# Scratch destination of the Pool spacing instructions in the final expert-output gather

A Trainium2 kernel in raw Bass, reviewed for correctness before it was run.

## The reference

~~~python
import numpy as np
import jax
import jax.numpy as jnp
def _softmax(x, axis=-1):
    return jax.nn.softmax(x, axis=axis)
def _gelu(x):
    return jax.nn.gelu(x, approximate=True)
def _silu(x):
    return jax.nn.silu(x)
def _sigmoid(x):
    return jax.nn.sigmoid(x)
def _layernorm(x, axis=-1, eps=1e-05):
    m = jnp.mean(x, axis=axis, keepdims=True)
    v = jnp.var(x, axis=axis, keepdims=True)
    return (x - m) / jnp.sqrt(v + eps)
def _scatter_add(tgt, idx, src, axis=0):
    return tgt.at[idx].add(src)
def _segment_sum(src, seg, n):
    return jax.ops.segment_sum(src, seg, n)
kernel_name = 'mk_seq_postln_d2_jaxref_r4_d4237e'
def setup_inputs(seed: int=0):
    np.random.seed(seed)
    _w = jnp.asarray
    def _L0_attn_setup():
        import jax, jax.numpy as jnp
        import numpy as np
        import math
        B, N, D, H, G = (4, 512, 256, 16, 512)
        HD = D // H
        MAX_SEQ = 512
        STRIDE = (G - 1) / max(MAX_SEQ - 1, 1)
        def _forward(x, Wqkvg, bqkvg, wave_frequency, wave_damping, wave_phase, field_coupling, Wout, bout):
            b, n, d = x.shape
            qkvg = x @ Wqkvg.T + bqkvg
            q, k, v, gate_raw = jnp.split(qkvg, 4, axis=-1)
            to_heads = lambda t: t.reshape(b, n, H, HD).transpose(0, 2, 1, 3)
            q, k, v = (to_heads(q), to_heads(k), to_heads(v))
            seq_pos = jnp.arange(n, dtype=jnp.float32)
            field_pos = jnp.clip(seq_pos * STRIDE, 0.0, G - 2)
            idx_lo = jnp.clip(field_pos.astype(jnp.int32), 0, G - 2)
            idx_hi = idx_lo + 1
            frac = jnp.clip(field_pos - idx_lo.astype(jnp.float32), 0.0, 1.0)
            w_lo = (1.0 - frac)[None, None, :, None]
            w_hi = frac[None, None, :, None]
            q_feat = jax.nn.elu(q) + 1.0
            k_feat = jax.nn.elu(k) + 1.0
            deposit = k_feat * v
            field = jnp.zeros((b, H, G, HD), deposit.dtype)
            field = field.at[:, :, idx_lo, :].add(deposit * w_lo)
            field = field.at[:, :, idx_hi, :].add(deposit * w_hi)
            t = jnp.arange(G, dtype=jnp.float32)
            alpha = jax.nn.softplus(wave_damping)[:, None]
            omega = wave_frequency[:, None]
            phi = wave_phase[:, None]
            kernels = jnp.exp(-alpha * t[None, :]) * jnp.cos(omega * t[None, :] + phi)
            kernels = kernels / jnp.clip(jnp.sum(jnp.abs(kernels), axis=1, keepdims=True), 1e-08)
            kernel_fft = jnp.fft.rfft(kernels, n=2 * G, axis=-1)
            field_fft = jnp.fft.rfft(field, n=2 * G, axis=2)
            convolved = jnp.fft.irfft(field_fft * kernel_fft[None, :, :, None], n=2 * G, axis=2)[:, :, :G, :]
            coupling = jax.nn.softmax(field_coupling, axis=-1)
            field_c = jnp.einsum('ij,bjgd->bigd', coupling, convolved)
            gathered = field_c[:, :, idx_lo, :] * w_lo + field_c[:, :, idx_hi, :] * w_hi
            wave_output = q_feat * gathered
            gate = jax.nn.sigmoid(gate_raw).reshape(b, n, H, HD).transpose(0, 2, 1, 3)
            output = (wave_output * gate).transpose(0, 2, 1, 3).reshape(b, n, d)
            return output @ Wout.T + bout
        key = jax.random.key(seed)
        ks = jax.random.split(key, 5)
        x = jax.random.normal(ks[0], (B, N, D), jnp.float32)
        Wqkvg = jax.random.normal(ks[1], (4 * D, D), jnp.float32) * 0.02
        Wqkvg = Wqkvg.at[3 * D:].set(0.0)
        bqkvg = jnp.concatenate([jnp.zeros(3 * D, jnp.float32), jnp.full((D,), 2.0, jnp.float32)])
        wave_frequency = jnp.linspace(0.3, 4.0, H, dtype=jnp.float32)
        wave_damping = jnp.linspace(-3.0, 0.5, H, dtype=jnp.float32)
        wave_phase = jnp.linspace(0.0, math.pi, H, dtype=jnp.float32)
        field_coupling = jnp.eye(H, dtype=jnp.float32) + jax.random.normal(ks[2], (H, H), jnp.float32) * 0.01
        Wout = jax.random.normal(ks[3], (D, D), jnp.float32) * 0.02
        bout = jnp.zeros(D, jnp.float32)
        return dict(x=x, Wqkvg=Wqkvg, bqkvg=bqkvg, wave_frequency=wave_frequency, wave_damping=wave_damping, wave_phase=wave_phase, field_coupling=field_coupling, Wout=Wout, bout=bout)
    _L0_attn_in = _L0_attn_setup()
    def _L0_ffn_setup():
        import jax, jax.numpy as jnp
        import numpy as np
        BLOCK = 16
        _GRID = jnp.array([0.0, 0.5, 1.0, 1.5, 2.0, 3.0, 4.0, 6.0], dtype=jnp.float32)
        _MID = jnp.array([0.25, 0.75, 1.25, 1.75, 2.5, 3.5, 5.0], dtype=jnp.float32)
        def fp4_quant_dequant(x):
            shape = x.shape
            xb = x.reshape(shape[:-1] + (shape[-1] // BLOCK, BLOCK))
            scale = jnp.max(jnp.abs(xb), axis=-1, keepdims=True) / 6.0
            scale = jnp.maximum(scale, jnp.float32(1e-12))
            xn = xb / scale
            idx = jnp.searchsorted(_MID, jnp.abs(xn))
            q = _GRID[idx] * jnp.sign(xn) * scale
            return q.reshape(shape)
        def fp4_linear(x, w):
            xq = fp4_quant_dequant(x)
            wq = fp4_quant_dequant(w)
            return jnp.einsum('bsk,nk->bsn', xq, wq)
        key = jax.random.key(seed)
        k1, k2, k3, k4 = jax.random.split(key, 4)
        H, I = (256, 704)
        x = jax.random.normal(k1, (4, 1024, H), dtype=jnp.float32)
        w_gate = jax.random.normal(k2, (I, H), dtype=jnp.float32) * 0.02
        w_up = jax.random.normal(k3, (I, H), dtype=jnp.float32) * 0.02
        w_down = jax.random.normal(k4, (H, I), dtype=jnp.float32) * 0.02
        return {'x': x, 'w_gate': w_gate, 'w_up': w_up, 'w_down': w_down}
    _L0_ffn_in = _L0_ffn_setup()
    def _L1_attn_setup():
        import jax, jax.numpy as jnp
        import numpy as np
        B, N, DIM_IN, DIM_INNER, DIM_OUT, WINDOW = (4, 1024, 256, 256, 256, 128)
        key = jax.random.key(seed)
        k1, k2, k3, k4 = jax.random.split(key, 4)
        x = jax.random.normal(k1, (B, N, DIM_IN), dtype=jnp.float32)
        w_qkv = jax.random.normal(k2, (DIM_IN, 3 * DIM_INNER), dtype=jnp.float32) / np.sqrt(DIM_IN)
        w_out = jax.random.normal(k3, (DIM_INNER, DIM_OUT), dtype=jnp.float32) / np.sqrt(DIM_INNER)
        b_out = jax.random.normal(k4, (DIM_OUT,), dtype=jnp.float32) * 0.01
        return {'x': x, 'w_qkv': w_qkv, 'w_out': w_out, 'b_out': b_out}
    _L1_attn_in = _L1_attn_setup()
    def _L1_ffn_setup():
        import jax, jax.numpy as jnp
        import numpy as np
        TOP_K = 2
        EPS = 1e-20
        key = jax.random.key(seed)
        ks = jax.random.split(key, 8)
        B, S, H, E, D = (4, 512, 256, 8, 512)
        s = 0.02
        return {'x': jax.random.normal(ks[0], (B, S, H), dtype=jnp.float32), 'Wr': jax.random.normal(ks[1], (H, E), dtype=jnp.float32) * s, 'Wg': jax.random.normal(ks[2], (E, H, D), dtype=jnp.float32) * s, 'Wu': jax.random.normal(ks[3], (E, H, D), dtype=jnp.float32) * s, 'Wd': jax.random.normal(ks[4], (E, D, H), dtype=jnp.float32) * s, 'Sg': jax.random.normal(ks[5], (H, D), dtype=jnp.float32) * s, 'Su': jax.random.normal(ks[6], (H, D), dtype=jnp.float32) * s, 'Sd': jax.random.normal(ks[7], (D, H), dtype=jnp.float32) * s}
    _L1_ffn_in = _L1_ffn_setup()
    _d = {'L0_attn_x': _L0_attn_in['x'], 'L0_attn_Wqkvg': _L0_attn_in['Wqkvg'], 'L0_attn_bqkvg': _L0_attn_in['bqkvg'], 'L0_attn_wave_frequency': _L0_attn_in['wave_frequency'], 'L0_attn_wave_damping': _L0_attn_in['wave_damping'], 'L0_attn_wave_phase': _L0_attn_in['wave_phase'], 'L0_attn_field_coupling': _L0_attn_in['field_coupling'], 'L0_attn_Wout': _L0_attn_in['Wout'], 'L0_attn_bout': _L0_attn_in['bout'], 'L0_ffn_w_gate': _L0_ffn_in['w_gate'], 'L0_ffn_w_up': _L0_ffn_in['w_up'], 'L0_ffn_w_down': _L0_ffn_in['w_down'], 'L1_attn_w_qkv': _L1_attn_in['w_qkv'], 'L1_attn_w_out': _L1_attn_in['w_out'], 'L1_attn_b_out': _L1_attn_in['b_out'], 'L1_ffn_Wr': _L1_ffn_in['Wr'], 'L1_ffn_Wg': _L1_ffn_in['Wg'], 'L1_ffn_Wu': _L1_ffn_in['Wu'], 'L1_ffn_Wd': _L1_ffn_in['Wd'], 'L1_ffn_Sg': _L1_ffn_in['Sg'], 'L1_ffn_Su': _L1_ffn_in['Su'], 'L1_ffn_Sd': _L1_ffn_in['Sd']}
    _x0 = _d['L0_attn_x']
    _d['L0_attn_x'] = jax.random.normal(jax.random.fold_in(jax.random.key(seed), 1), (4, 1024, 256), dtype=_x0.dtype)
    del _x0
    return _d
def reference(L0_attn_x, L0_attn_Wqkvg, L0_attn_bqkvg, L0_attn_wave_frequency, L0_attn_wave_damping, L0_attn_wave_phase, L0_attn_field_coupling, L0_attn_Wout, L0_attn_bout, L0_ffn_w_gate, L0_ffn_w_up, L0_ffn_w_down, L1_attn_w_qkv, L1_attn_w_out, L1_attn_b_out, L1_ffn_Wr, L1_ffn_Wg, L1_ffn_Wu, L1_ffn_Wd, L1_ffn_Sg, L1_ffn_Su, L1_ffn_Sd):
    def _L0_attn_ref(x, Wqkvg, bqkvg, wave_frequency, wave_damping, wave_phase, field_coupling, Wout, bout):
        import jax, jax.numpy as jnp
        import numpy as np
        import math
        B, N, D, H, G = (4, 512, 256, 16, 512)
        HD = D // H
        MAX_SEQ = 512
        STRIDE = (G - 1) / max(MAX_SEQ - 1, 1)
        def _forward(x, Wqkvg, bqkvg, wave_frequency, wave_damping, wave_phase, field_coupling, Wout, bout):
            b, n, d = x.shape
            qkvg = x @ Wqkvg.T + bqkvg
            q, k, v, gate_raw = jnp.split(qkvg, 4, axis=-1)
            to_heads = lambda t: t.reshape(b, n, H, HD).transpose(0, 2, 1, 3)
            q, k, v = (to_heads(q), to_heads(k), to_heads(v))
            seq_pos = jnp.arange(n, dtype=jnp.float32)
            field_pos = jnp.clip(seq_pos * STRIDE, 0.0, G - 2)
            idx_lo = jnp.clip(field_pos.astype(jnp.int32), 0, G - 2)
            idx_hi = idx_lo + 1
            frac = jnp.clip(field_pos - idx_lo.astype(jnp.float32), 0.0, 1.0)
            w_lo = (1.0 - frac)[None, None, :, None]
            w_hi = frac[None, None, :, None]
            q_feat = jax.nn.elu(q) + 1.0
            k_feat = jax.nn.elu(k) + 1.0
            deposit = k_feat * v
            field = jnp.zeros((b, H, G, HD), deposit.dtype)
            field = field.at[:, :, idx_lo, :].add(deposit * w_lo)
            field = field.at[:, :, idx_hi, :].add(deposit * w_hi)
            t = jnp.arange(G, dtype=jnp.float32)
            alpha = jax.nn.softplus(wave_damping)[:, None]
            omega = wave_frequency[:, None]
            phi = wave_phase[:, None]
            kernels = jnp.exp(-alpha * t[None, :]) * jnp.cos(omega * t[None, :] + phi)
            kernels = kernels / jnp.clip(jnp.sum(jnp.abs(kernels), axis=1, keepdims=True), 1e-08)
            kernel_fft = jnp.fft.rfft(kernels, n=2 * G, axis=-1)
            field_fft = jnp.fft.rfft(field, n=2 * G, axis=2)
            convolved = jnp.fft.irfft(field_fft * kernel_fft[None, :, :, None], n=2 * G, axis=2)[:, :, :G, :]
            coupling = jax.nn.softmax(field_coupling, axis=-1)
            field_c = jnp.einsum('ij,bjgd->bigd', coupling, convolved)
            gathered = field_c[:, :, idx_lo, :] * w_lo + field_c[:, :, idx_hi, :] * w_hi
            wave_output = q_feat * gathered
            gate = jax.nn.sigmoid(gate_raw).reshape(b, n, H, HD).transpose(0, 2, 1, 3)
            output = (wave_output * gate).transpose(0, 2, 1, 3).reshape(b, n, d)
            return output @ Wout.T + bout
        return _forward(x, Wqkvg, bqkvg, wave_frequency, wave_damping, wave_phase, field_coupling, Wout, bout)
    def _L0_ffn_ref(x, w_gate, w_up, w_down):
        import jax, jax.numpy as jnp
        import numpy as np
        BLOCK = 16
        _GRID = jnp.array([0.0, 0.5, 1.0, 1.5, 2.0, 3.0, 4.0, 6.0], dtype=jnp.float32)
        _MID = jnp.array([0.25, 0.75, 1.25, 1.75, 2.5, 3.5, 5.0], dtype=jnp.float32)
        def fp4_quant_dequant(x):
            shape = x.shape
            xb = x.reshape(shape[:-1] + (shape[-1] // BLOCK, BLOCK))
            scale = jnp.max(jnp.abs(xb), axis=-1, keepdims=True) / 6.0
            scale = jnp.maximum(scale, jnp.float32(1e-12))
            xn = xb / scale
            idx = jnp.searchsorted(_MID, jnp.abs(xn))
            q = _GRID[idx] * jnp.sign(xn) * scale
            return q.reshape(shape)
        def fp4_linear(x, w):
            xq = fp4_quant_dequant(x)
            wq = fp4_quant_dequant(w)
            return jnp.einsum('bsk,nk->bsn', xq, wq)
        gate = fp4_linear(x, w_gate)
        y = fp4_linear(x, w_up)
        h = jax.nn.silu(gate) * y
        return fp4_linear(h, w_down)
    def _L1_attn_ref(x, w_qkv, w_out, b_out):
        import jax, jax.numpy as jnp
        import numpy as np
        B, N, DIM_IN, DIM_INNER, DIM_OUT, WINDOW = (4, 1024, 256, 256, 256, 128)
        b, n, _ = x.shape
        w = WINDOW
        scale = DIM_INNER ** (-0.5)
        qkv = jnp.einsum('bnd,de->bne', x, w_qkv)
        q, k, v = jnp.split(qkv, 3, axis=-1)
        nw = n // w
        win = lambda t: t.reshape(b, nw, w, DIM_INNER)
        q, k, v = (win(q), win(k), win(v))
        kp = jnp.pad(k, ((0, 0), (1, 0), (0, 0), (0, 0)))
        k2 = jnp.concatenate([kp[:, :-1], kp[:, 1:]], axis=2)
        v2 = k2
        sim = jnp.einsum('bwid,bwjd->bwij', q, k2) * scale
        i, j = (w, 2 * w)
        mask = jnp.triu(jnp.ones((i, j), dtype=bool), j - i + 1)
        mask_value = -jnp.finfo(sim.dtype).max
        sim = jnp.where(mask[None, None], mask_value, sim)
        attn = jax.nn.softmax(sim, axis=-1)
        out = jnp.einsum('bwij,bwjd->bwid', attn, v2)
        out = out.reshape(b, n, DIM_INNER)[:, :n]
        return jnp.einsum('bnd,de->bne', out, w_out) + b_out
    def _L1_ffn_ref(x, Wr, Wg, Wu, Wd, Sg, Su, Sd):
        import jax, jax.numpy as jnp
        import numpy as np
        TOP_K = 2
        EPS = 1e-20
        B, S, H = x.shape
        T = B * S
        xt = x.reshape(T, H)
        scores = jax.nn.softmax(xt @ Wr, axis=-1)
        topk_w, topk_idx = jax.lax.top_k(scores, TOP_K)
        topk_w = topk_w / (topk_w.sum(axis=-1, keepdims=True) + EPS)
        g = jax.nn.silu(jnp.einsum('th,ehd->etd', xt, Wg))
        u = jnp.einsum('th,ehd->etd', xt, Wu)
        out_all = jnp.einsum('etd,edh->eth', g * u, Wd)
        tok = jnp.arange(T)[:, None]
        gathered = out_all[topk_idx, tok, :]
        out = jnp.sum(gathered * topk_w[..., None], axis=1).reshape(B, S, H)
        shared = jax.nn.silu(x @ Sg) * (x @ Su) @ Sd
        return out + shared
    x = L0_attn_x
    x = _layernorm(x + _L0_attn_ref(x, L0_attn_Wqkvg, L0_attn_bqkvg, L0_attn_wave_frequency, L0_attn_wave_damping, L0_attn_wave_phase, L0_attn_field_coupling, L0_attn_Wout, L0_attn_bout), axis=-1)
    x = _layernorm(x + _L0_ffn_ref(x, L0_ffn_w_gate, L0_ffn_w_up, L0_ffn_w_down), axis=-1)
    x = _layernorm(x + _L1_attn_ref(x, L1_attn_w_qkv, L1_attn_w_out, L1_attn_b_out), axis=-1)
    x = _layernorm(x + _L1_ffn_ref(x, L1_ffn_Wr, L1_ffn_Wg, L1_ffn_Wu, L1_ffn_Wd, L1_ffn_Sg, L1_ffn_Su, L1_ffn_Sd), axis=-1)
    return x
_drawn_inputs = setup_inputs
def setup_inputs(seed=0):
    import zlib
    import numpy as np
    out = dict(_drawn_inputs(seed))
    spreads = {'L0_attn_bout': (0.0, 0.1)}
    factors = {'L1_attn_b_out': 6.247,
     'L1_ffn_Wr': 3.867,
     'L1_ffn_Wg': 3.368,
     'L1_ffn_Wu': 3.339,
     'L1_ffn_Wd': 3.336,
     'L1_ffn_Sg': 3.046,
     'L1_ffn_Su': 3.006,
     'L1_ffn_Sd': 3.026}
    for name, (base, spread) in spreads.items():
        noise = np.random.default_rng([zlib.crc32(name.encode()), seed]).standard_normal(out[name].shape)
        drawn = base * np.exp(spread * noise) if base else spread * noise
        out[name] = jnp.asarray(drawn.astype(out[name].dtype))
    for name, factor in factors.items():
        out[name] = (out[name] * factor).astype(out[name].dtype)
    return out
~~~

## The kernel before

This version failed with a data race:

~~~text
RaceCondition: Single-core race (core 0)
WRITE(pause_217) without proper synchronization with prior op WRITE(pause_217) which is Pool instruction #326, but this WRITE is only synchronized with Pool instructions through #324.
Prior Instruction I-2338 :  PL TensorTensor out=[dt.float32@pause_217_set:[[128, 128], [1, 64]]] in=[dt.float32@zrow_54_set:[[256, 128], [1, 64]], dt.float32@zrow_54_set:[[256, 128], [1, 64]]] op=AluOpType.add 
Current Instruction I-2346 :  PL TensorTensor out=[dt.float32@pause_217_set:[[128, 128], [1, 64]]] in=[dt.float32@zrow_54_set:[[256, 128], [1, 64]], dt.float32@zrow_54_set:[[256, 128], [1, 64]]] op=AluOpType.add 
~~~

Parts that the change does not touch are left out, as marked.

~~~python
import concourse.bass as bass
from concourse import mybir
from contextlib import ExitStack
F32 = mybir.dt.float32
F32R = mybir.dt.float32r
BF16, F16 = mybir.dt.bfloat16, mybir.dt.float16
U32, U16 = mybir.dt.uint32, mybir.dt.uint16
ALU = mybir.AluOpType
ACT = mybir.ActivationFunctionType
AX = mybir.AxisListType
P = 128
B, N, D = 4, 1024, 256
T = B * N
NT = T // P
TB = N // P
KD = D // P
NCH = T // 512
CH = 512
HEADS, G = 16, 512
HD = D // HEADS
LAST = G - 2
EPS = 1e-5
SCALE = D ** -0.5
TWO_PI = 6.2831850
ROUND = 12582912.0
C_ID, C_IOTA, C_CAUSAL, C_CHAN = 0, 128, 640, 896
C_HALF = 912
C_EPS = 920
C_TRI, C_ONE, C_DOWN = 928, 1056, 1184
C_TOKEN = 1192
C_END = 1224
FF = 704
FFP = 768
FT = FFP // P
E = 8
EH = 512
EW = 2 * KD * EH + EH // P * D
SLOT = 2 * EW
NE = 2 * NT + E - 1
TOKEN_0 = T // 2
DIRECT = 6
GROUPS = ((DIRECT, 8),) + tuple((i, min(i + 4, NE)) for i in range(8, NE, 4))
STAGES = 6
PARTS = 2 * (2 * KD * EH + EH // P * D) // (2 * D)
SLOTS = 3
AHEAD = 2
RX = 6
ORDER = ((0, 1, 6, 7, 4, 5, 2, 3), (4, 5, 2, 3, 0, 1, 6, 7))
COLUMN = (0, 1, 6, 7, 2, 3, 4, 5)
FEATURE = ((1, 5, 3), (3, 5, 1))
NP = NT // 2
EARLY_AT = 76 * 1024
TOP = 133 * 1024
BLK = 16
BELOW_ONE = 1 - 2.0 ** -24
MAGIC = 1.0625 * 2.0 ** 22
XB, HB = 2 * D // BLK, 2 * FF // BLK
# ... lines 58 to 64 left out
def build(nc, cst, xT, x, wqkvgT, wave_cols, bias_cols, coupling_rows, woutT, bout, wgu_rows, wd_rows, wqk_T, wo_rows, bo, wr, experts, out):
    ctx = ExitStack()
    with ctx:
# ... lines 68 to 76 left out
        def sem(name):
            return ctx.enter_context(nc.semaphore(name))
        arena = ctx.enter_context(nc.sbuf_tensor("arena", [P, 206 * 1024 // 4], F32))
        base = nc.sbuf_base - 206 * 1024
        PS = ctx.enter_context(nc.psum_tensor("PS", [P, 8, 512], F32))
        X = sb("X", [P, NT, D])
        C = sb("C", [P, C_END])
# ... lines 84 to 86 left out
        rstd = sb("rstd", [P, 8])
        zrow = sb("zrow", [P, D])
        kept = place["at"]
        XS = nc.dram_tensor("tokens_by_expert", [NE * P, D], F32).ap()
        XD = nc.dram_tensor("tokens", [T, D], F32).ap()
        XTD = nc.dram_tensor("tokens_transposed", [NCH, P, KD, CH], F32).ap()
        YS = nc.dram_tensor("expert_outputs", [NE * P, D], F32).ap()
# ... lines 94 to 100 left out
        MC = sb("MC", [P, KD, D])
        place["at"] += 3 * 4 * KD * D
        QG = sb("QG", [P, KD, 2, N])
        DEP = sb("DEP", [P, KD, CH])
# ... lines 105 to 107 left out
        Y = sb("Y", [P, KD, CH])
# ... lines 109 to 116 left out
        ob, obr = sb("ob", [2, D]), sb("obr", [2, 2, D], F32R)
        onr = sb("onr", [2, P], F32R)
        nmr = sb("nmr", [P, 8])
        sm = sb("sm", [P, 24, KD])
        cpl, cpe = sb("cpl", [P, KD, HEADS]), sb("cpe", [P, KD, HEADS])
        cs = sb("cs", [P, 4, KD])
        wraw = nc.alloc_sbuf_tensor_at("wraw", [P, KD, 4 * D], F32, offset=base + wave_at)
        woraw = sb("woraw", [P, KD, D])
        place["at"] = kept + 32 * 1024
        WGh, WGl = sb("WGh", [P, 2 * KD, FFP], F32R), sb("WGl", [P, 2 * KD, FFP], F32R)
        bx, bm = sb("bx", [P, 2, 2 * D]), sb("bm", [P, 2, 2 * D], BF16)
        bq = sb("bq", [P, 2 * D])
        assert place["at"] <= features_end
        WD = sb("WD", [P, FT, D])
        place["at"] += 4 * FT * D
        hx, hm = sb("hx", [P, 2, 2 * FF]), sb("hm", [P, 2, 2 * FF], BF16)
        qsc, qinv = sb("qsc", [P, 2, XB + HB]), sb("qinv", [P, XB + HB])
        hq = sb("hq", [P, 2, 2, FFP])
        bxh, bxl = sb("bxh", [P, 2, 2, KD, P], F32R), sb("bxl", [P, 2, 2, KD, P], F32R)
        bmv, brs, bnm = sb("bmv", [P, 2, 2, 2]), sb("brs", [P, 2, 2]), sb("bnm", [P, 2, 2])
        hv = sb("hv", [P, 2, FF])
        ffn_end = place["at"]
        place["at"] = kept
        wrow = sb("wrow", [P, 3, 2 * FFP])
        wsc, winv = sb("wsc", [P, 2, 2 * FFP // BLK]), sb("winv", [P, 2 * FFP // BLK])
        wq1 = [sb("wq1_0", [P, 2 * FFP])]
        wq2 = sb("wq2", [P, 2, 2 * FFP], BF16)
        assert place["at"] <= kept + 32 * 1024
        place["at"] = kept + 32 * 1024 + 4 * 2 * FFP
        wq1.append(sb("wq1_1", [P, 2 * FFP]))
        place["at"] = kept
        hs = sb("hs", [P, 2, FF])
        assert place["at"] <= kept + 4 * 4 * FFP
        place["at"] = ffn_end
        htf = sb("htf", [P, 2, FT, P])
        (ld_b, q_scaled, q_sized, q_grid, wq_b, wt, wt_hi, wt_lo, xq_n, xq_m, xq_a, xq_b, xt, xt_hi, xt_lo, gu, hs_done, hq_b, ht, ht_hi,
         down, b_sum, b_mv, b_rs, b_ln, up_) = (sem("b_" + n) for n in (
            "ld", "q_scaled", "q_sized", "q_grid", "wq_b", "wt", "wt_hi", "wt_lo", "xq_n", "xq_m", "xq_a", "xq_b", "xt", "xt_hi", "xt_lo",
            "gu", "hs_done", "hq_b", "ht", "ht_hi", "down", "sum", "mv", "rs", "ln", "up"))
        assert place["at"] <= kept + TOP
        place["at"] = kept + TOP
        rx = sb("rx", [P, RX, KD, CH])
        place["at"] = kept + TOP + 8 * 1024
        cw = sb("cw", [P, 3, KD, D])
        cwh, cwl = sb("cwh", [P, 3, KD, D], F32R), sb("cwl", [P, 3, KD, D], F32R)
        QKh, QKl = sb("QKh", [P, 2, KD, D], F32R), sb("QKl", [P, 2, KD, D], F32R)
        ob2 = sb("ob2", [P, D])
        place["at"] = kept
        XTh, XTl = sb("XTh", [P, 2, KD, P + CH], F32R), sb("XTl", [P, 2, KD, P + CH], F32R)
        YTh, YTl = sb("YTh", [P, 2, KD, CH], F32R), sb("YTl", [P, 2, KD, CH], F32R)
        Zh, Zl = sb("Zh", [P, 2, 5, D], F32R), sb("Zl", [P, 2, 5, D], F32R)
        cmv, crs, cnm = sb("cmv", [P, 2, 4, 2]), sb("crs", [P, 2, 4]), sb("cnm", [P, 2, 4])
        sc = sb("sc", [P, 4, D])
        sneg, ssum, sinv = (sb(n, [P, 4]) for n in ("sneg", "ssum", "sinv"))
        PTh, PTl = sb("PTh", [P, 4, D], F32R), sb("PTl", [P, 4, D], F32R)
        assert place["at"] <= kept + EARLY_AT
        (c_ld, c_whi, c_wlo, c_wp, c_whi2, c_wlo2, c_xt, c_xhi, c_xlo, c_y, c_yhi, c_ylo, c_z, c_zhi, c_zlo, c_sim, c_max,
         c_exp, c_pt, c_phi, c_plo, c_pv, c_res, c_bias, c_mv, c_rs, c_ln) = (sem("c_" + n) for n in (
            "ld", "whi", "wlo", "wp", "whi2", "wlo2", "xt", "xhi", "xlo", "y", "yhi", "ylo", "z", "zhi", "zlo", "sim", "max",
            "exp", "pt", "phi", "plo", "pv", "res", "bias", "mv", "rs", "ln"))
        place["at"] = kept + EARLY_AT
        place["at"] += 4 * SLOT
        SWh, SWl = sb("SWh", [P, EW], F32R), sb("SWl", [P, EW], F32R)
        shared_raw = nc.alloc_sbuf_tensor_at("shared_raw", [P, EW], F32, offset=base + place["at"] - 4 * EW)
        wrr = sb("wrr", [P, KD, P])
        pos = sb("pos", [P, 2, NT], mybir.dt.int32)
        token_of = sb("token_of", [P, NE], mybir.dt.int32)
        freed = sb("freed", [P, 4])
        gate = sb("gate", [P, 2, NT])
        of_tile = sb("of_tile", [P, NE + 1], mybir.dt.int32)
        cum_tiles = sb("cum_tiles", [P, E], mybir.dt.int32)
        xe = sb("xe", [P, 2, D])
        ye = sb("ye", [P, 2, D])
        assert place["at"] <= kept + TOP
        Hh, Hl = sb("Hh", [P, 4, CH], F32R), sb("Hl", [P, 4, CH], F32R)
        gs, hb = sb("gs", [P, 2, EH]), sb("hb", [P, 2, EH])
        wide_down = nc.alloc_sbuf_tensor_at("wide_down", [P, EH // P * D], F32, offset=base + place["at"] + 4 * 1024)
        inner = [nc.alloc_sbuf_tensor_at(f"inner{c}", [P, 4, CH], F32, offset=base + place["at"] - 8 * 1024 * (3 - c)) for c in range(AHEAD)]
        heh, hel = sb("heh", [P, 2, 4, P], F32R), sb("hel", [P, 2, 4, P], F32R)
        place["at"] = kept
        in_tile = sb("in_tile", [P, NT, 2, NE + 1], F16)
        inc_ = sb("inc_", [P, NT, E])
        tri, ones = sb("tri", [P, P], F32R), sb("ones", [P, P], F32R)
        rt = [sb(f"rt{i}", [P, NT]) for i in range(6)]
        r8 = [sb(f"r8{i}", [P, E]) for i in range(5)]
        assert place["at"] <= kept + 12 * 1024
        place["at"] = kept + TOP + 30112
        oh2, slot, tot, tmp = (sb(n, [P, NT, E]) for n in ("oh2", "slot", "tot", "tmp"))
        ohr = sb("ohr", [P, NT * E], F32R)
        place["at"] = kept + TOP + 30112
        xd = sb("xd", [P, DIRECT - 2, D])
        place["at"] = kept
        even_rows = sb("even_rows", [P, 2, 4, D])
        xeh, xel = sb("xeh", [P, 2, KD, P], F32R), sb("xel", [P, 2, KD, P], F32R)
        DTh, DTl = sb("DTh", [P, 2, KD, CH], F32R), sb("DTl", [P, 2, KD, CH], F32R)
        slot_at = place["at"]
        EWs = sb("EWs", [P, SLOTS * SLOT], F32R)
        raw_of = [nc.alloc_sbuf_tensor_at(f"raw_of{n}", [P, EW], F32, offset=base + slot_at + 4 * (n * SLOT + EW)) for n in range(SLOTS)]
        hi_of, lo_of = ([EWs[:, n * SLOT + i * EW:n * SLOT + (i + 1) * EW] for n in range(SLOTS)] for i in range(2))
        place["at"] = slot_at - 8 * 1024 - 16 * 1024 - 4 * 1024
        late_rows = sb("late_rows", [P, KD, CH])
        place["at"] = slot_at + 4 * SLOT
        in_row = sb("in_row", [P, NT, 2, P], F16)
        posf, tilef = sb("posf", [P, NT, 2]), sb("tilef", [P, NT, 2])
        tile_of, row_of = sb("tile_of", [P, NT, 2, 2], F16), sb("row_of", [P, NT, 2, 2], F16)
        bigt = sb("bigt", [P, NE + 1, E])
        past, third = sb("past", [P, NE + 1]), sb("third", [P, NE + 1])
        columns = sb("columns", [P, P], F16)
        sco, oh1 = sb("sco", [P, NT, E]), sb("oh1", [P, NT, E])
        tokens = sb("tokens", [P, NT, 4], F16)
        assert place["at"] <= slot_at + 8 * SLOT
        place["at"] = slot_at
        gathered = [sb(f"gathered{c}", [P, 2, 4, D]) for c in range(NCH)]
        mv4 = sb("mv4", [P, NCH, 4, 2])
        rstd4, nmr4 = sb("rstd4", [P, NCH, 4]), sb("nmr4", [P, NCH, 4])
        pause = sb("pause", [P, 2, 64])
        d_rt, d_rx = sem("d_rt"), sem("d_rx")
        (d_ld, d_xhi, d_xlo, d_lg, d_max, d_exp, d_oh, d_pre, d_raw, d_shi, d_slo, d_gu, d_si,
         d_hb, d_hhi, d_hlo, d_dn, d_add, d_xe0, d_xe1, e_t, e_xhi, e_xlo, e_gu, e_si, e_hb, e_ht, e_hhi, e_hlo, e_dn, e_y,
         e_st0, e_st1, w_ready, d_mv, d_rs, d_ln) = (sem("d_" + n) for n in (
            "ld", "xhi", "xlo", "lg", "max", "exp", "oh", "pre", "raw", "shi", "slo", "gu", "si",
            "hb", "hhi", "hlo", "dn", "add", "xe0", "xe1", "et", "exhi", "exlo", "egu", "esi", "ehb", "eht", "ehhi", "ehlo",
            "edn", "ey", "est0", "est1", "wready", "mv", "rs", "ln"))
        d_gr = [sem("d_gathered" + str(i)) for i in range(NCH)]
        x_kept, d_tile, d_row, d_table, d_token_of, d_stage0, d_stage1, d_rows, d_row0, d_row1, d_last = (
            sem("d_" + n) for n in ("x_kept", "tile", "row", "table", "token_of", "stage0", "stage1", "rows", "row0", "row1", "last"))
        d_stage = (d_stage0, d_stage1)
        stages = [even_rows[:, i] for i in range(2)]
        stages += [t[:, 2 * i:2 * i + 2].rearrange("p a (b d) -> p (a b) d", d=D).bitcast(F32) for t in (Hh, Hl) for i in range(2)]
        d_xe, e_st = (d_xe0, d_xe1), (e_st0, e_st1)
        d_raw2 = sem("d_raw_on")
        xt_kept, d_lx, p_dev, high_part = (sem("d_" + n) for n in ("xt_kept", "lx", "p_dev", "high_part"))
        (ld_c, ld_wq, ld_wc, ld_x, ld_wo, ld_cp, ld_x0, ld_x1, s_out) = (
            sem(n) for n in ("ld_c", "ld_wq", "ld_wc", "ld_x", "ld_wo", "ld_cp", "ld_x0", "ld_x1", "s_out"))
        ld_xc = (ld_x0, ld_x1)
        (wq_hi, wq_lo, x_hi, x_lo, proj, act_q, dve_a, dve_v, act_s, dve_s, turns_done, pe_s) = (
            sem(n) for n in ("wq_hi", "wq_lo", "x_hi", "x_lo", "proj", "act_q", "dve_a", "dve_v",
                             "act_s", "dve_s", "turns_done", "pe_s"))
        (mix_set, kernel_set, mix_scaled, y_sum, coup, wave0, w_tail, oproj, ob_rows, ln_sum, ln_done) = (
            sem(n) for n in ("mix_set", "kernel_set", "mix_scaled", "y_sum", "coup", "wave0", "w_tail",
                             "oproj", "ob_rows", "ln_sum", "ln_done"))
        mv_done, rs_done, act_g, act_k = sem("mv_done"), sem("rs_done"), sem("act_g"), sem("act_k")
        weights = []
        for g in range(6):
            hi, lo = ((WGh[:, g], WGl[:, g]) if g < 4 else
                      (WD[:, 3 * (g - 4):3 * (g - 3)].rearrange("p a c -> p (a c)"), None))
            bank = (0, 6)[g % 2] if g < 4 else 5
            weights.append((hi, lo, PS[:, bank:bank + 2].rearrange("p a c -> p (a c)")[:, 0:FFP]))
        PHASE = (11, 20, 21, 23)
        TABLES = tuple(zip((cosA, sinA, cosB, sinB), (F1, F2, S1, S2)))
        block = ctx.enter_context(nc.Block())
        @block.sync
        def _(sp):
            sp.dma_start(wraw[:], wqkvgT).then_inc(ld_wq, 16)
            for h in range(2):
                sp.dma_start(xraw[:, h], xT[:, :, h * CH:(h + 1) * CH]).then_inc(ld_xc[h], 16)
            sp.dma_start(woraw[:], woutT).then_inc(ld_wo, 16)
            sp.dma_start(ob[:], bout.partition_broadcast(2)).then_inc(ld_wo, 16)
            sp.dma_start(X[:], x).then_inc(ld_x, 16)
            with sp.Fori(1, B) as b:
                for h in range(2):
                    sp.wait_ge(x_hi, 2 * b + h - 1)
                    sp.wait_ge(x_lo, 2 * b + h - 1)
                    sp.dma_start(xraw[:, h], xT[:, :, bass.ds((2 * b + h) * CH, CH)]).then_inc(ld_xc[h], 16)
            sp.wait_ge(proj, 8 * 2 * B)
            sp.dma_start(wrow[:, 0], wgu_rows[:, 0]).then_inc(ld_b, 16)
            sp.dma_start(wrow[:, 1], wgu_rows[:, 1]).then_inc(ld_b2, 16)
            sp.dma_start(wrow[:, 2], wd_rows).then_inc(ld_b2, 16)
            sp.wait_ge(ln_done, B)
            sp.dma_start(cw[:, 0:2], wqk_T).then_inc(c_ld, 16)
            sp.dma_start(cw[:, 2], wo_rows).then_inc(c_ld, 16)
            sp.dma_start(ob2[:], bo.partition_broadcast(P)).then_inc(c_ld, 16)
            sp.wait_ge(b_ln, NP)
            sp.dma_start(shared_raw[:], experts[E]).then_inc(d_raw, 16)
            sp.dma_start(wrr[:], wr).then_inc(d_ld, 16)
            sp.dma_start(raw_of[2][:], experts[0]).then_inc(d_raw, 16)
            def rows_kept(c):
                sp.wait_ge(c_ln, c + 1)
                sp.dma_start(XD.rearrange("(n p) d -> p n d", p=P)[:, bass.ds(4 * c, 4)], X[:, bass.ds(4 * c, 4)]).then_inc(x_kept, 16)
            def transposed_kept(c):
                sp.wait_ge(d_rx, c + 1)
                sp.dma_start(XTD[c], rx[:, c % RX]).then_inc(xt_kept, 16)
            with sp.Fori(0, NCH - 1) as c:
                rows_kept(c)
            sp.wait_ge(d_lg, 1)
            sp.dma_start(raw_of[0][:], experts[1]).then_inc(d_raw, 16)
            transposed_kept(2)
            transposed_kept(3)
            rows_kept(NCH - 1)
            sp.dma_start(wide_down[:], experts[E][:, 2 * KD * EH:]).then_inc(d_ld, 16)
            for c in range(4, NCH):
                transposed_kept(c)
            def store(i, h):
                sp.wait_ge(e_y, i + 1)
                sp.dma_start(YS[bass.ds(i * P, P)], ye[:, h]).then_inc(e_st[h], 16)
            with sp.Fori(0, NE // 2) as r:
                for h in range(2):
                    store(2 * r + h, h)
            store(NE - 1, 0)
            for c in range(NCH):
                sp.wait_ge(d_ln, c + 1)
                if c == NCH - 1:
                    sp.wait_ge(d_last, 1)
                sp.dma_start(out[:, bass.ds(4 * c, 4)], X[:, bass.ds(4 * c, 4)]).then_inc(s_out, 16)
            sp.wait_ge(s_out, 16 * NCH)
        @block.scalar
        def _(act):
            act.dma_start(wc[:], wave_cols).then_inc(ld_wc, 16)
            act.dma_start(bc[:], bias_cols).then_inc(ld_wc, 16)
            act.dma_start(cpl[:], coupling_rows).then_inc(ld_cp, 16)
            act.dma_start(C[:], cst).then_inc(ld_c, 16)
            act.wait_ge(ld_wq, 16)
            for k in range(KD):
                act.activation(WQh[:, k], wraw[:, k], ACT.Copy).then_inc(wq_hi, 1)
            def split_x(b, h):
                act.wait_ge(ld_xc[h], 16 * (b + 1))
                wait(act, proj, 8 * (2 * b + h - 1))
                act.activation(xh[:, h], xraw[:, h], ACT.Copy).then_inc(x_hi, 1)
            split_x(0, 0)
            split_x(0, 1)
            act.wait_ge(dve_s, 1)
            for m in range(KD):
                act.activation(cpe[:, m], cpl[:, m], ACT.Exp, bias=cs[:, 0, m:m + 1], accum_out=cs[:, 1, m:m + 1]).then_inc(act_s, 1)
            act.wait_ge(ld_wc, 32)
            act.activation(sm[:, 0], wc[:, 1], ACT.Abs)
            act.drain()
            act.activation(sm[:, 1], sm[:, 0], ACT.Exp, scale=-1.0)
            act.activation(sm[:, 2], wc[:, 1], ACT.Exp)
            act.drain()
            act.activation(sm[:, 3], sm[:, 1], ACT.Ln, bias=1.0).then_inc(act_s, 1)
            def features(b, h):
# ... lines 348 to 647 left out
        def _(pool):
            pool.memset(zrow[:], 0.0)
            def split_low(b, h):
                pool.wait_ge(x_hi, 2 * b + h + 1)
# ... lines 652 to 663 left out
            def inverse_deviation(b):
                pool.wait_ge(mv_done, b + 1)
                wait(pool, ln_done, b)
                pool.tensor_tensor(rstd[:], mv[:, :, 1], C[:, C_EPS:C_EPS + TB], ALU.add)
                pool.tensor_tensor(nmr[:], zrow[:, 0:TB], mv[:, :, 0], ALU.subtract)
                pool.drain()
                pool.tensor_tensor(rstd[:], rstd[:], C[:, C_HALF:C_HALF + TB], ALU.pow)
# ... lines 671 to 705 left out
            def deviation(v, par):
                pool.wait_ge(b_mv, v + 1)
                wait(pool, b_ln, v - 1)
                pool.tensor_tensor(brs[:, par], bmv[:, par, :, 1], C[:, C_EPS:C_EPS + 2], ALU.add)
                pool.tensor_tensor(bnm[:, par], zrow[:, 0:2], bmv[:, par, :, 0], ALU.subtract)
                pool.drain()
                pool.tensor_tensor(brs[:, par], brs[:, par], C[:, C_HALF:C_HALF + 2], ALU.pow)
# ... lines 713 to 722 left out
            dequantise_weights(2)
            for u in range(4):
                step(u, u % 2)
            with pool.Fori(2, NP // 2 - 1) as r:
                step(2 * r, 0)
                step(2 * r + 1, 1)
            for u in range(NP - 2, NP + 1):
                step(u, u % 2)
            pool.wait_ge(c_ld, 48)
            def add_bias(c, h):
                pool.wait_ge(c_xt, c + 1)
                rows = X[:, bass.ds(4 * c, 4)]
                pool.tensor_tensor(rows, rows, ob2[:, :].unsqueeze(1).to_broadcast([P, 4, D]), ALU.add).then_inc(c_bias, 1)
            def deviation2(c, h):
                pool.wait_ge(c_mv, c + 1)
                wait(pool, c_ln, c - 1)
                pool.tensor_tensor(crs[:, h], cmv[:, h, :, 1], C[:, C_EPS:C_EPS + 4], ALU.add)
                pool.tensor_tensor(cnm[:, h], zrow[:, 0:4], cmv[:, h, :, 0], ALU.subtract)
                pool.drain()
                pool.tensor_tensor(crs[:, h], crs[:, h], C[:, C_HALF:C_HALF + 4], ALU.pow)
                pool.drain()
                pool.tensor_tensor(cnm[:, h], cnm[:, h], crs[:, h], ALU.mult).then_inc(c_rs, 1)
            def step_chunk(c, h):
                if live(c, -2, NCH - 2):
                    add_bias(c + 2, h)
                if live(c, 1, NCH + 1):
                    deviation2(c - 1, 1 - h)
            pool.wait_ge(up_, NT)
            pool.memset(XTh[:, 0, :, 0:P].bitcast(F32), 0.0)
            pool.memset(XTl[:, 0, :, 0:P].bitcast(F32), 0.0).then_inc(c_bias, 1)
            add_bias(0, 0)
            step(NP + 1, 1)
            add_bias(1, 1)
            step(NP + 2, 0)
            step_chunk(0, 0)
            step_chunk(1, 1)
            with pool.Fori(1, B - 1) as b:
                for h in range(2):
                    step_chunk(2 * b + h, h)
            for c in range(NCH - 2, NCH + 1):
                step_chunk(c, c % 2)
            def split_expert(e):
                n = (e + 2) % SLOTS
                hi, lo, raw = (t.rearrange("p (n d) -> p n d", d=D) for t in (hi_of[n], lo_of[n], raw_of[n][:]))
                pool.tensor_tensor(hi, raw, zrow[:, :].unsqueeze(1).to_broadcast([P, EW // D, D]), ALU.add)
                pool.drain()
                pool.tensor_tensor(lo, raw, hi.bitcast(F32), ALU.subtract).then_inc(w_ready, 1)
            def split_part(e, n):
                place_, half, cols = (e + 2) % SLOTS, n % 2, slice(n // 2 * 2 * D, (n // 2 + 1) * 2 * D)
                hi, lo, raw = (t[:, cols].rearrange("p (n d) -> p n d", d=D) for t in (hi_of[place_], lo_of[place_], raw_of[place_]))
                if half == 0:
                    pool.tensor_tensor(hi, raw, zrow[:, :].unsqueeze(1).to_broadcast([P, 2, D]), ALU.add).then_inc(high_part, 1)
                else:
                    pool.wait_ge(high_part, PARTS // 2 * (e - 2) + n // 2 + 1)
                    last_ = pool.tensor_tensor(lo, raw, hi.bitcast(F32), ALU.subtract)
                    if n == PARTS - 1:
                        last_.then_inc(w_ready, 1)
            def fetch(out_, i, done):
                pool.indirect_dma_start(out=out_, out_offset=None, in_=XD,
                                        in_offset=bass.IndirectOffsetOnAxis(ap=token_of[:, i:i + 1], axis=0)).then_inc(done, 16)
            def keep(g):
                first, end = GROUPS[g]
                pool.wait_ge(d_stage[g % 2], 16 * sum(GROUPS[n][1] - GROUPS[n][0] for n in range(g % 2, g + 1, 2)))
                wait(pool, d_rows, 16 * g)
                pool.dma_start(XS[first * P:end * P].rearrange("(n p) d -> p n d", p=P), stages[g % STAGES][:, 0:end - first]).then_inc(d_rows, 16)
            def gather_tokens(first, end, split=None, part=0, every_=2):
                for g in range(first, end):
                    if g >= STAGES:
                        pool.wait_ge(d_rows, 16 * (g - STAGES + 1))
                    for n, i in enumerate(range(*GROUPS[g])):
                        fetch(stages[g % STAGES][:, n], i, d_stage[g % 2])
                        if split is not None and n % every_ == every_ - 1:
                            split_part(split, part)
                            part += 1
                    if g > 0:
                        keep(g - 1)
            def load_expert(e):
                if e >= SLOTS:
                    used = pool.value_load(cum_tiles[0:1, e - SLOTS:e - SLOTS + 1], min_val=1, max_val=NE)
                    pool.wait_ge(e_dn, used)
                    pool.tensor_tensor(freed[:], zrow[:, 0:4], zrow[:, 0:4], ALU.add)
                pool.dma_start(raw_of[(e + 2) % SLOTS][:], experts[e]).then_inc(d_raw2, 16)
            def loaded(e):
                pool.wait_ge(d_raw2, 16 * (e - 1))
                split_expert(e)
            pool.wait_ge(x_kept, 16 * NCH)
            pool.wait_ge(d_token_of, 1)
            for i in range(DIRECT):
                if i >= 2:
                    pool.wait_ge((d_row0, d_row1)[i % 2], 16 * (i // 2))
                fetch(xe[:, i] if i < 2 else xd[:, i - 2], i, (d_row0, d_row1)[i % 2])
            load_expert(2)
            gather_tokens(0, 2)
            pool.wait_ge(d_dn, 2 * AHEAD)
            pool.wait_ge(d_raw2, 16)
            gather_tokens(2, 8, split=2)
            gather_tokens(8, 9)
            load_expert(3)
            gather_tokens(9, 10)
            pool.wait_ge(d_raw2, 16 * 2)
            gather_tokens(10, 12, split=3, every_=1)
            gather_tokens(12, 14, split=3, part=8)
            gather_tokens(14, len(GROUPS))
            load_expert(4)
            keep(len(GROUPS) - 1)
            loaded(4)
            for e in range(5, E):
                load_expert(e)
                loaded(e)
            def gather(c):
                for t in range(4):
                    for j in range(2):
                        pool.indirect_dma_start(out=gathered[c][:, j, t], out_offset=None, in_=YS,
                                                in_offset=bass.IndirectOffsetOnAxis(ap=pos[:, j, 4 * c + t:4 * c + t + 1], axis=0)
                                                ).then_inc(d_gr[c], 16)
                        pool.tensor_tensor(pause[:, j], zrow[:, 0:64], zrow[:, 0:64], ALU.add)
            def deviation4(n, first, end):
                pool.wait_ge(d_mv, end)
                chunks = slice(first, end)
                eps, half = (C[:, at:at + 4].unsqueeze(1).to_broadcast([P, end - first, 4]) for at in (C_EPS, C_HALF))
                zeros = zrow[:, 0:4].unsqueeze(1).to_broadcast([P, end - first, 4])
                pool.tensor_tensor(rstd4[:, chunks], mv4[:, chunks, :, 1], eps, ALU.add)
                pool.tensor_tensor(nmr4[:, chunks], zeros, mv4[:, chunks, :, 0], ALU.subtract).then_inc(p_dev, 1)
                pool.wait_ge(p_dev, 2 * n + 1)
                pool.tensor_tensor(rstd4[:, chunks], rstd4[:, chunks], half, ALU.pow).then_inc(p_dev, 1)
                pool.wait_ge(p_dev, 2 * n + 2)
                pool.tensor_tensor(nmr4[:, chunks], nmr4[:, chunks], rstd4[:, chunks], ALU.mult).then_inc(d_rs, end - first)
            pool.wait_ge(e_st0, 16 * ((NE + 1) // 2))
            pool.wait_ge(e_st1, 16 * (NE // 2))
            for c in range(NCH - 1):
                gather(c)
            deviation4(0, 0, 2)
            gather(NCH - 1)
            for n, (first, end) in enumerate(((2, 5), (5, 6), (6, 7), (7, 8))):
                deviation4(n + 1, first, end)
        @block.vector
        def _(dve):
            dve.wait_ge(ld_cp, 16)
            dve.tensor_reduce(cs[:, 0], cpl[:], AX.X, ALU.max, negate=True).then_inc(dve_s, 1)
            dve.wait_ge(ld_wc, 32)
            dve.tensor_scalar(sm[:, 6], wc[:, 0], 0.15915494309189535, None, ALU.mult)
            dve.tensor_scalar(sm[:, 7], wc[:, 2], 0.15915494309189535, None, ALU.mult)
            dve.tensor_scalar(nbc[:], bc[:, 6:8], 0.5, None, ALU.mult)
            dve.memset(sm[:, 14], 0.25)
            dve.memset(sm[:, 15], 0.0)
            dve.drain()
            dve.tensor_scalar(sm[:, 4].bitcast(U32), sm[:, 6].bitcast(U32), 0xFFFFF000, None, ALU.bitwise_and)
            dve.tensor_scalar(sm[:, 13], sm[:, 7], ROUND, ROUND, ALU.add, ALU.subtract)
            dve.drain()
            dve.tensor_tensor(sm[:, 5], sm[:, 6], sm[:, 4], ALU.subtract)
            dve.tensor_tensor(sm[:, 17], sm[:, 7], sm[:, 13], ALU.subtract)
            dve.drain()
            dve.tensor_scalar(sm[:, 16], sm[:, 17], 0.25, None, ALU.add)
            dve.drain()
            for i in range(4):
                dve.tensor_scalar(sm[:, PHASE[i]], sm[:, 14 + i], TWO_PI, None, ALU.mult)
            for k in range(KD):
                dve.wait_ge(wq_hi, k + 1)
                dve.tensor_tensor(WQl[:, k], wraw[:, k], WQh[:, k].bitcast(F32), ALU.subtract).then_inc(wq_lo, 1)
            dve.wait_ge(act_s, 2)
            dve.reciprocal(cs[:, 2], cs[:, 1]).then_inc(dve_s, 1)
            dve.wait_ge(ld_c, 16)
            iota = C[:, C_IOTA:C_IOTA + CH]
            for m in range(KD):
                dve.tensor_scalar(F1[:, m], iota, sm[:, 4, m:m + 1], None, ALU.mult)
                dve.tensor_scalar(F2[:, m], iota, sm[:, 5, m:m + 1], None, ALU.mult)
            dve.drain()
            dve.tensor_scalar(S1[:], F1[:], ROUND, ROUND, ALU.add, ALU.subtract)
            dve.tensor_scalar(S2[:], F2[:], ROUND, ROUND, ALU.add, ALU.subtract)
            dve.drain()
            dve.tensor_tensor(F1[:], F1[:], S1[:], ALU.subtract)
            dve.tensor_tensor(F2[:], F2[:], S2[:], ALU.subtract)
            dve.drain()
            dve.tensor_tensor(Wv[:, 0, :, 0:CH], F1[:], F2[:], ALU.add)
            dve.drain()
            for i, (table, turns) in enumerate(TABLES):
                for m in range(KD):
                    dve.tensor_scalar(turns[:, m], Wv[:, 0, m, 0:CH], sm[:, 14 + i, m:m + 1], ROUND, ALU.add, ALU.add)
                dve.drain()
                dve.scalar_tensor_tensor(turns[:, 0:KD], turns[:, 0:KD], ROUND, Wv[:, 0, :, 0:CH], ALU.subtract, ALU.subtract).then_inc(turns_done, 1)
            dve.wait_ge(ld_wo, 32)
            dve.tensor_copy(onr[:], C[0:2, C_ONE:C_ONE + P])
            dve.tensor_copy(obr[:, 1], ob[:])
            dve.drain()
            dve.tensor_tensor(obr[:, 0], ob[:], obr[:, 1].bitcast(F32), ALU.subtract)
            dve.drain()
            dve.tensor_copy(obr[0:1, 0], ob[0:1, :]).then_inc(ob_rows, 1)
            def queries(c):
                for m in range(KD):
                    dve.wait_ge(act_q, KD * c + m + 1)
                    dve.scalar_tensor_tensor(qf[:, m], eq[:, m], 1.0, rq[:, m], ALU.min, ALU.add).then_inc(dve_a, 1)
            def keys(c):
                for m in range(KD):
                    dve.wait_ge(act_k, KD * c + m + 1)
                    dve.scalar_tensor_tensor(kf[:, m], ek[:, m], 1.0, rk[:, m], ALU.min, ALU.add).then_inc(dve_a, 1)
            def half(b, par, h):
                c = 2 * b + h
                tok = slice(h * CH, (h + 1) * CH)
                if h == 0:
                    queries(c)
                    keys(c)
                else:
                    keys(c)
                    queries(c)
                dve.drain()
                for m in range(KD):
                    dve.wait_ge(act_g, KD * c + m + 1)
                    dve.scalar_tensor_tensor(QG[:, m, par, tok], eg[:, m], 1.0, qf[:, m], ALU.add, ALU.mult).then_inc(dve_a, 1)
                for m in range(KD):
                    dve.wait_ge(proj, 8 * c + ORDER[h].index(6 + m) + 1)
                    if h == 0:
                        dve.scalar_tensor_tensor(DEP[:, m], PS[:, 6 + m], bc[:, 4 + m:5 + m], kf[:, m],
                                                 ALU.add, ALU.mult).then_inc(dve_v, 1)
                    else:
                        dve.scalar_tensor_tensor(kf[:, m], PS[:, 6 + m], bc[:, 4 + m:5 + m], kf[:, m],
                                                 ALU.add, ALU.mult, accum_out=dsum[:, m, 0:1]).then_inc(dve_v, 1)
                dve.drain()
            half(0, 0, 0)
            dve.wait_ge(act_s, 3)
            dve.tensor_scalar(sm[:, 9], sm[:, 1], 1.0, -1.0, ALU.add, ALU.add)
            dve.tensor_scalar(sm[:, 18], sm[:, 2], 1.0, None, ALU.add)
            dve.tensor_tensor(sm[:, 19], sm[:, 3], sm[:, 1], ALU.mult)
            dve.tensor_scalar(sm[:, 22], wc[:, 1], 0.0, None, ALU.max)
            dve.drain()
            dve.tensor_scalar(sm[:, 10], sm[:, 9], 0.0, None, ALU.is_equal)
            dve.reciprocal(sm[:, 18], sm[:, 18])
            dve.drain()
            dve.tensor_tensor(sm[:, 9], sm[:, 9], sm[:, 10], ALU.add)
            dve.tensor_tensor(sm[:, 10], sm[:, 10], sm[:, 1], ALU.mult)
            dve.drain()
            dve.reciprocal(sm[:, 9], sm[:, 9])
# ... lines 954 to 1854 left out
OUT_SHAPE = (P, NT, D)
# ... lines 1856 to 1904 left out
def kernel(**inputs):
# ... lines 1906 to 1910 left out
    args = [nc.dram_tensor(name, a.shape, mybir.dt.from_np(a.dtype), kind="ExternalInput").ap() for name, a in arrays.items()]
    y = nc.dram_tensor("y", OUT_SHAPE, F32, kind="ExternalOutput").ap()
# ... lines 1913 to 1916 left out
~~~

## The change

In the last phase, Pool issues 64 indirect gathers of expert output rows and puts a short elementwise add after each one to space them out. The add's result is never used. This version gives each spacing add its own 28-column piece of `pause`, indexed by token tile and by choice `j`, instead of two 64-column pieces that every tile shares. No two of these adds then write the same bytes, so they need no ordering among themselves.

~~~diff
--- before.py
+++ after.py
@@ -228,9 +228,9 @@
         place["at"] = slot_at
         gathered = [sb(f"gathered{c}", [P, 2, 4, D]) for c in range(NCH)]
         mv4 = sb("mv4", [P, NCH, 4, 2])
         rstd4, nmr4 = sb("rstd4", [P, NCH, 4]), sb("nmr4", [P, NCH, 4])
-        pause = sb("pause", [P, 2, 64])
+        pause = sb("pause", [P, NT, 2, 28])
         d_rt, d_rx = sem("d_rt"), sem("d_rx")
         (d_ld, d_xhi, d_xlo, d_lg, d_max, d_exp, d_oh, d_pre, d_raw, d_shi, d_slo, d_gu, d_si,
          d_hb, d_hhi, d_hlo, d_dn, d_add, d_xe0, d_xe1, e_t, e_xhi, e_xlo, e_gu, e_si, e_hb, e_ht, e_hhi, e_hlo, e_dn, e_y,
          e_st0, e_st1, w_ready, d_mv, d_rs, d_ln) = (sem("d_" + n) for n in (
@@ -834,9 +834,9 @@
                     for j in range(2):
                         pool.indirect_dma_start(out=gathered[c][:, j, t], out_offset=None, in_=YS,
                                                 in_offset=bass.IndirectOffsetOnAxis(ap=pos[:, j, 4 * c + t:4 * c + t + 1], axis=0)
                                                 ).then_inc(d_gr[c], 16)
-                        pool.tensor_tensor(pause[:, j], zrow[:, 0:64], zrow[:, 0:64], ALU.add)
+                        pool.tensor_tensor(pause[:, 4 * c + t, j], zrow[:, 0:28], zrow[:, 0:28], ALU.add)
             def deviation4(n, first, end):
                 pool.wait_ge(d_mv, end)
                 chunks = slice(first, end)
                 eps, half = (C[:, at:at + 4].unsqueeze(1).to_broadcast([P, end - first, 4]) for at in (C_EPS, C_HALF))
~~~

## The check

The check is the build for the chip, then a run in the instruction-level simulator with its race detector on. The run must end, and the outputs must be finite and agree with the reference within bounds. The ways it can end:

A. it passes
B. a data race: two accesses to the same memory (SBUF, PSUM or DRAM) that nothing orders, a PSUM bank conflict among them
C. a semaphore race: a wait that different increments can meet, or an increment or clear that is not ordered with a wait and can change what the wait sees
D. deadlock or hang: instructions wait on each other for ever, whether the build finds the cycle, the simulator stops, or the run times out
E. NaN or inf turns up in an output or on the way
F. wrong values: finite, but they differ from the reference by more than the check allows
G. a read of memory that was never written or still holds another tile's data, or an access out of bounds
H. the build refuses the kernel: no space, an operand or instruction that the hardware rules do not allow, or a check of the builder such as low-precision accumulation
I. the chip stops the program with an error

## The review, before the run

**The reported race.** The old `pause[:, j]` had two pieces, rewritten for every `t`, with nothing between one write and the next that waits on Pool. The new target is `pause[:, 4 * c + t, j]`. With `c` in 0..7, `t` in 0..3 and `j` in 0..1, that gives 64 distinct pieces. `gather(c)` runs once per chunk: seven times in the loop, then `gather(NCH - 1)`. Every piece is therefore written exactly once and never read, so no write-after-write remains inside `pause`.

**Shape.** `pause` is `[P, NT, 2, 28]` with NT = 32, so the index reaches 31 and stays in bounds. Output and both inputs are `[128, 28]`. `zrow` has 256 columns and is written only by the first memset.

**Space and overlap (least trusted place).** The tensor grows from 512 B to 32·2·28·4 = 7168 B per partition, and no assert follows it. Offsets from `kept`:
- `even_rows`, `xeh`/`xel` and `DTh`/`DTl` take 8192 + 4096 + 16384 B, so `slot_at` is 28672.
- The eight `gathered` tensors take 65536 B and end at 94208.
- `mv4`, `rstd4` and `nmr4` take 512 B, so `pause` covers 94720..101888.
- EW = 3072 and SLOT = 6144 floats, so `EWs` covers 28672..102400.
- `SWh` starts at `EARLY_AT + 4 * SLOT` = 77824 + 24576 = 102400.

The new end is 512 B short of `SWh`. `pos`, `token_of` and `ye` lie higher still. The routing scratch from `in_row` to `tokens` ends near 76096, below `pause`.

**What used those bytes before.** They lie inside the low/raw half of slot 2 (90112..102400). The last expert placed there is 6, since (6+2)%3 = 2. The old `pause` touched only gate/up columns. The new one also covers most of the down weights, from 98304 on, so the ordering has to hold for the down matmuls too.
- Raw load by DMA: `loaded(6)` waits `d_raw2` ≥ 80, and experts 2..6 make five increments of 16.
- Pool's own write of `lo` increments `w_ready`, which releases PE. The old error says Pool was ordered through #324 when the first pause was #326, which fits the last `lo` write being covered.
- PE reads, down matmuls included, precede each tile's output. SP stores only after `e_y`, and Pool waits `e_st0` ≥ 16·36 and `e_st1` ≥ 16·35. Those are exactly the 36 even and 35 odd stores of NE = 71, so every tile is finished before the first gather.

The old version's first pause writes passed through the same chain.

**Gather destinations.** Each `gathered[c][:, j, t]` is written once, with eight increments of 16 on its own `d_gr[c]`. None overlaps `pause`. The change does not touch these counts.

**`deviation4`.** Five calls each add 2 to `p_dev`. The waits are 2n+1 and 2n+2, and every increment and wait is on Pool. `d_rs` receives 2+3+1+1+1 = 8. The first inverse-deviation write comes before the `nmr4` instruction that carries the increment, so the wait covers both. These tensors end at 94720, where `pause` begins.

**Deadlock and numerics.** No wait or increment was added. A shorter add changes only the pacing, and no semaphore depends on its length. The sums are zeros and reach no output.

**Remaining doubt.** The earlier run stopped at a second-tile pause write, so the later gathers and the final normalisation were not exercised in that run. Omitted code could also still use bytes in 95232..101888, though no shown allocation that is live this late does.

A 0.87, B 0.06, C 0.01, D 0.01, E 0.005, F 0.025, G 0.01, H 0.005, I 0.005.

Forecast: A.

## The result

The version passed the check. It also gave the right result on a Trainium2 chip.

## Why

**No scratch piece is written twice.** The failing version reported a write of `pause` against an earlier write of `pause`, with Pool ordered only through #324 while the earlier write was #326. The new target is `pause[:, 4 * c + t, j]`. With `c` in 0..7, `t` in 0..3 and `j` in 0..1 it names 64 different pieces, and `gather(c)` runs once per chunk. Nothing shown reads `pause`. No wait was added: the reported pair no longer exists because its bytes differ. The before and after runs, which differ only in these two lines, decide this point.

A smaller index would have kept the race. With `pause[:, t, j]`, the second chunk would rewrite the first chunk's pieces, and no Pool wait stands between `gather(0)` and `gather(1)` (not run).

**The larger tensor still fits.** All offsets are counted from `kept`, with `sb` taken to add no padding, since its definition is not printed. `slot_at` is 28672. The eight `gathered` tensors end at 94208, and `mv4`, `rstd4` and `nmr4` end at 94720. `pause` takes 32·2·28·4 = 7168 bytes and ends at 101888. `SWh` begins at 77824 + 24576 = 102400.

The gap allows 1920 floats, or 30 columns for each of 64 pieces. Thirty-two columns would run 512 bytes into `SWh`, and the old 64 would end at 111104. No assert follows `pause`, so nothing printed would have stopped it at the build; `sb` itself is not printed. Whether `SWh` is still read so late depends on lines that are not printed (not run).

**The bytes were released by their earlier users.** The range 94720..101888 lies in the raw/low half of weight slot 2, at 90112..102400. Expert 6 is the last one placed there. The new `pause` reaches its down weights, from 98304 on, which the old one did not.
- The load is ordered by `pool.wait_ge(d_raw2, 16 * (e - 1))`: 80 for expert 6, which is five increments of 16 from experts 2 to 6.
- Pool's own low-part write lies far enough back. After it come the `freed` add for expert 7 and expert 7's two split instructions, before any `pause`. So it is at most #322 if the earlier `pause` write is #326, and the message grants order through #324.
- The readers of the weights are covered by the stores. SP issues each store after `sp.wait_ge(e_y, i + 1)`. Pool waits for `16 * ((NE + 1) // 2)` and `16 * (NE // 2)`, which for NE = 71 are 36 and 35 completions. SP's loop gives 35 to each, and `store(NE - 1, 0)` gives the 36th. No expert tile is unfinished when the first spacing add runs.

Had Pool waited only for the store of a tile before expert 6's last one, expert 6's later tiles could still have been reading weights in the bytes that `pause` now covers (not run).

**The rest of the phase.** The earlier run stopped at the race and could not vouch for what follows. The counts are consistent: eight increments of 16 on each `d_gr[c]`, `p_dev` waits of 2n+1 and 2n+2 over five calls, and 2+3+1+1+1 = 8 on `d_rs`. The run now confirms this stretch.

**What is not settled.** The lines that take `w_ready` and raise `e_y` are not printed, so the last link, from weight reads to `e_y`, rests on the clean run. How much delay each spacing add must supply, and whether 28 columns give it with any margin, is not shown.

## On a chip

The simulator pass leaves open how the 64 gathers pace out on real hardware, now that each spacing add covers 28 columns instead of 64; the Trainium skill's "Debugging Trainium Hangs" names too many Pool-queue descriptors for their SBUF area as a cause of hangs. The chip run gave the right result, but nothing shown measures the margin.

## The review in hindsight

The forecast was right. The step that decided it was "Every piece is therefore written exactly once and never read", followed by placing the grown tensor at 94720..101888 and finding the next allocation at 102400. The review then asked who had used those bytes and noted that the new range reaches down weights the old one did not touch.

One step was stated without its ground. "the first pause was #326" and "a second-tile pause write" tie the message to loop trips, and the message gives neither an offset nor a trip; the reading does fit the code, where the first add to repeat a piece is the second tile's. Counting back from any `pause` write at #326 past expert 7's split and the `freed` add reaches the same conclusion about expert 6's low-part write, so the forecast did not depend on it.

## What to carry to other kernels

When a race on a scratch destination is cured by giving each write its own piece, count the index over every trip to see that no piece repeats. Then treat the larger tensor as a new allocation: compute its end against the next live one, above all where no assert follows. List the earlier users of every newly covered byte and find the wait that retires each. The Trainium skill's "GPSIMD Engine Reference" states that consecutive Pool instructions are not a barrier between the Q7 cores; the race detector here also asked for an order between two Pool writes of the same bytes, so a result that nobody reads can still be reported as a race.
